# A change to a kernel

A Trainium2 kernel in raw Bass. Each change is traced through the code before it is run; then its result is given, and at the end why.

## The inputs

From the reference program:

~~~python
kernel_name = 'mk_prb_d1_jaxref_r8_83dc16'
~~~

The reference program's inputs, by name, type and shape:

~~~text
L0_attn_hidden_states: float32 [4, 1024, 256]
L0_attn_w_q: float32 [256, 256]
L0_attn_w_k: float32 [256, 256]
L0_attn_w_v: float32 [256, 256]
L0_attn_w_o: float32 [256, 256]
L0_attn_eg_w1: float32 [64, 256]
L0_attn_eg_b1: float32 [64]
L0_attn_eg_w2: float32 [1, 64]
L0_attn_eg_b2: float32 [1]
L0_attn_memory_gate: float32 [16]
L0_attn_fine_memories: float32 [4, 16, 16, 16]
L0_attn_fine_memory_norms: float32 [4, 16, 16]
L0_ffn_gate_weight: float32 [8, 256]
L0_ffn_w_gate: float32 [8, 176, 256]
L0_ffn_w_up: float32 [8, 176, 256]
L0_ffn_w_down: float32 [8, 256, 176]
L0_ffn_sw_gate: float32 [352, 256]
L0_ffn_sw_up: float32 [352, 256]
L0_ffn_sw_down: float32 [256, 352]
~~~

## The kernel

This version passes the check below. Parts that the changes do not touch are left out, as marked.

~~~python
import numpy as np
import concourse.bass as bass
from concourse import mybir
from contextlib import ExitStack
F32 = mybir.dt.float32
F32R = mybir.dt.float32r
BF16 = mybir.dt.bfloat16
I32 = mybir.dt.int32
ALU = mybir.AluOpType
ACT = mybir.ActivationFunctionType
AX = mybir.AxisListType
P = 128
B, SEQ, H = 4, 1024, 256
T = B * SEQ
NTA = T // P
NT = SEQ // P
NS = 2
ST = SEQ // NS
TS = ST // P
KC = H // P
NH, HD, NM = 16, 16, 4
HH = NH // KC
HE = HD + 1
E, F, FS = 8, 176, 352
TOP = 2
FC = F // 2
G1 = H // 4
EPS = 1e-6
LN_EPS = 1e-5
NP = NH // 2
PP = NP // KC
# ... lines 32 to 34 left out
WN = CC + 2 * (NM + 1)
BP = 512 // WN
NB3 = -(-NP // BP)
SF = (P, P, FS - 2 * P)
# ... lines 39 to 44 stand in the diff
WQKV = KC * 3 * H
W_PIECE, Q_PIECE = WUP // B, WQKV // B
D_PIECE = E * 2 * H // B
def places(nc, scope):
    def sb(name, shape, dt=F32):
        return scope.enter_context(nc.sbuf_tensor(name, shape, dt))
    def bank(name):
        return scope.enter_context(nc.psum_tensor(name, [P, 512], F32))
    def sem(name):
        return scope.enter_context(nc.semaphore(name))
# ... lines 55 to 59 left out
def chain(eng, done, before=0):
    links = [0]
    def link(ins):
        links[0] += 1
# ... lines 64 to 70 stand in the diff
        x_in = [sb(f"x_in{u}", [P, NT, H]) for u in range(2)]
        xn = [sb(f"xn{u}", [P, NT, H]) for u in range(2)]
# ... lines 73 to 75 left out
        sd = [sb(f"sd{i}", [P, len(SF), H], F32R) for i in range(2)]
        stage_w = sb("stage_w", [P, W_PIECE + Q_PIECE])
        stage_d = sb("stage_d", [FC, D_PIECE])
# ... lines 79 to 86 stand in the diff
        ln_eps, half_neg, neg = sb("ln_eps", [P, NT]), sb("half_neg", [P, NT]), sb("neg", [P, NT])
        varp, rstd, shift = sb("varp", [P, NT]), sb("rstd", [P, NT]), sb("shift", [P, NT])
        logit = sb("logit", [P, NT, E])
        r_b, r_c = sb("r_b", [P, NT, E]), sb("r_c", [P, NT, E])
        r_s = sb("r_s", [P, TOP, NT, E])
        r_m = sb("r_m", [P, 4, NT])
        mask = sb("mask", [P, NT + 1, E], BF16)
# ... lines 94 to 105 stand in the diff
            taken[buffer] += size
            return part if m is None else part.rearrange("p (n m) -> p n m", m=m)
# ... lines 108 to 111 left out
        blk_first, blk_e, start = (carve("w", NI) for _ in range(3))
# ... lines 113 to 116 left out
        exs = silu[:, 0, 0:TOP * NTA * E].rearrange("p (k t e) -> p k t e", k=TOP, e=E)
        moved = hf[:, 0, 0:TOP * NTA * E].rearrange("p (t e) -> p t e", e=E)
        ps_a = [bank(f"t_a{i}") for i in range(2)]
        ps_g = [bank(f"t_g{i}") for i in range(2)]
        ps_u = [bank(f"t_u{i}") for i in range(2)]
# ... lines 122 to 130 stand in the diff
        s_g, s_u, s_silu, s_gu, s_hh, s_hl, s_y, s_base = (
            sem("t_g"), sem("t_u"), sem("t_silu"), sem("t_gu"), sem("t_hh"), sem("t_hl"), sem("t_y"),
            sem("t_base"))
        s_lgT, s_lg, s_mask, s_pre, s_pos, s_slot = (
            sem("t_lgT"), sem("t_lg"), sem("t_mask"), sem("t_pre"), sem("t_pos"), sem("t_slot"))
        s_tab, s_exp = sem("t_tab"), sem("t_exp")
        s_wh, s_wl, s_dve, s_pool = sem("t_wh"), sem("t_wl"), sem("t_dve"), sem("t_pool")
        POOL_LINKS = 3
        NB = NS * len(SF)
        per_batch = [
            (s_stage, 48), (s_bst[0], 16), (s_bst[1], 16), (s_mv, 1),
# ... lines 142 to 148 stand in the diff
        st_g = flat[0][:, 0:n_g].rearrange("p (k n) -> p k n", k=KC)
        st_u = flat[0][:, n_g:n_g + n_u].rearrange("p (k n) -> p k n", k=KC)
        st_d = flat[1][:, 0:len(SF) * H].rearrange("p (f n) -> p f n", f=len(SF))
# ... lines 152 to 161 left out
        def _(sp):
            def tokens(u, index):
                sp.dma_start(x_in[u][:, :, :], x_tok[bass.ds(index, 1), :, :, :]
                             .rearrange("b p t c -> p (b t) c")).then_inc(s_x[u], 16)
            sp.wait_ge(s_x[0], 16)
            tokens(0, 0)
            sp.dma_start(st_g, d["sg_t"].rearrange("(k p) n -> p k n", p=P)).then_inc(s_sw, 16)
            sp.dma_start(st_u, d["su_t"].rearrange("(k p) n -> p k n", p=P)).then_inc(s_sw, 16)
# ... lines 170 to 181 stand in the diff
                                 ).then_inc(s_stage, 16)
                    sp.dma_start(stage_w[:, W_PIECE:], d["w_qkv"][:, bass.ds((b - 2) * Q_PIECE, Q_PIECE)]
                                 ).then_inc(s_stage, 16)
                    sp.dma_start(stage_d[:, :], d["wd_all"][:, bass.ds((b - 2) * D_PIECE, D_PIECE)]
                                 ).then_inc(s_stage, 16)
                    sp.wait_ge(s_xn, b * NT + NT)
                    sp.dma_start(xn_d[bass.ds(b - 2, 1), :, :, :].rearrange("b p t c -> p (b t) c"),
                                 xn[u][:, :, :]).then_inc(s_xst[u], 16)
# ... lines 190 to 200 stand in the diff
        @block.tensor
        def _(pe):
            pe.wait_ge(s_pro, 1)
# ... lines 204 to 209 stand in the diff
                    for s in range(NS):
                        pe.wait_ge(s_xn, b * NT + (s + 1) * TS)
                        for kc in range(KC):
                            if s:
                                pe.wait_ge(s_xl, b * NS * KC + kc + 1)
                            else:
                                pe.wait_ge(s_lg, b * NS)
                            for j in range(TS):
                                mm = pe.transpose(ps_a[kc][:, j * P:(j + 1) * P],
                                                  xn[u][:, s * TS + j, kc * P:(kc + 1) * P],
                                                  c["ident"][:, :])
                            mm.then_inc(s_xT, 1)
                    def hidden(k):
# ... lines 223 to 225 left out
                        if k % len(SF) == 0:
                            pe.wait_ge(s_xl, b * NS * KC + (s + 1) * KC)
                        pe.wait_ge(s_silu, b * NB + k - 1)
                        if k == 0:
                            pe.wait_ge(s_pos, b)
                        for kc in range(KC):
                            mm = three(pe, ps_g[k % 2][0:rows, :],
                                       [sg[i][:, kc, f * P:f * P + rows] for i in range(2)],
                                       [xT[i][:, kc, sup] for i in range(2)], kc == 0, kc == KC - 1)
                        mm.then_inc(s_g, 1)
                        rows = SF[f]
                        pe.wait_ge(s_gu, b * NB + k - 1)
                        for kc in range(KC):
                            mm = three(pe, ps_u[k % 2][0:rows, :],
                                       [su[i][:, kc, f * P:f * P + rows] for i in range(2)],
                                       [xT[i][:, kc, sup] for i in range(2)], kc == 0, kc == KC - 1)
                        mm.then_inc(s_u, 1)
                    def logits(s):
                        pe.wait_ge(s_silu, b * NB + s * len(SF) + 1)
                        pe.wait_ge(s_xl, b * NS * KC + KC + s + 1)
                        if s:
# ... lines 247 to 253 stand in the diff
                    def down(s):
                        pe.wait_ge(s_hl, b * NB + (s + 1) * len(SF))
# ... lines 256 to 261 stand in the diff
                                           [sd[i][0:SF[f], f, :] for i in range(2)],
                                           f == 0, f == len(SF) - 1)
                            if j % 2:
                                mm.then_inc(s_y, 1)
                    hidden(0)
# ... lines 267 to 274 stand in the diff
                    down(1)
                    pe.wait_ge(s_mask, b + 1)
                    pe.wait_ge(s_silu, b * NB + NB)
                    pe.matmul(ps_g[0][:, 0:(NT + 1) * E], before_bf[:, :],
                              mask[:, :, :], start=True, stop=False)
                    for i in range(NT):
                        mm = pe.matmul(ps_g[0][:, (i + 1) * E:(NT + 1) * E], ones_bf[:, :],
# ... lines 282 to 287 stand in the diff
                act.dma_start(to, source).then_inc(c["s_load"], 16)
# ... lines 289 to 293 left out
            def normed(b, u, stored):
                act.wait_ge(s_rstd, b + 1)
                act.wait_ge(s_xst[u], stored)
# ... lines 297 to 301 left out
            with act.Fori(0, B // 2) as it:
                for u in range(2):
                    b = it * 2 + (2 + u)
                    for s in range(NS):
                        for kc in range(KC):
                            act.wait_ge(s_xT, b * NS * KC + s * KC + kc + 1)
                            act.activation(xT[0][:, kc, s * ST:(s + 1) * ST], ps_a[kc][:, :],
                                           ACT.Copy).then_inc(s_xh, 1)
                    def silu_of(k):
                        s, f = k // len(SF), SF_ORDER[k % len(SF)]
                        act.wait_ge(s_g, b * NB + k + 1)
                        act.wait_ge(s_gu, b * NB + k - 1)
# ... lines 314 to 320 stand in the diff
                        s, f = k // len(SF), SF_ORDER[k % len(SF)]
                        act.wait_ge(s_gu, b * NB + k + 1)
                        act.wait_ge(s_y, b * 2 * NS + 2 * s)
                        act.activation(hT[0][0:SF[f], f, :], hf[0:SF[f], k % 2, :], ACT.Copy).then_inc(s_hh, 1)
                    def logits_out(s):
                        act.wait_ge(s_lgT, b * NS + s + 1)
                        act.wait_ge(s_slot, b)
# ... lines 328 to 338 left out
                    act.wait_ge(s_stage, b * 48 + 48)
                    for part, st, size in pieces:
                        act.activation(w[part][0][:, bass.ds((b - 2) * size, size)], st, ACT.Copy).then_inc(s_wh, 1)
# ... lines 342 to 347 left out
                    normed(b + 1, 1 - u, (it + 1 + u) * 16)
            act.wait_ge(s_slot, B + 2)
            act.wait_ge(s_wl, (B + 2) * 3)
# ... lines 351 to 357 stand in the diff
            dve.memset(ln_eps[:, :], LN_EPS)
            dve.memset(neg[:, :], -1.0)
            dve.memset(half_neg[:, :], -0.5).then_inc(s_neg, 1)
            def norm_stats(b, u, loaded):
                dve.wait_ge(s_x[u], loaded)
                dve.wait_ge(s_xn, b * NT)
                for t in range(NT):
                    ins = dve.bn_stats(stats[:, t, :], x_in[u][:, t, :])
                ins.then_inc(s_st, 1)
                dve.wait_ge(s_st, b + 1)
                dve.memset(tick[:, :], 0.0)
                for t in range(NT):
                    ins = dve.bn_aggr(meanvar[:, t, :], stats[:, t, :])
                ins.then_inc(s_mv, 1)
            norm_stats(2, 0, 32)
            dve.wait_ge(c["s_load"], c["n_load"] * 16)
            dve.tensor_copy(before_bf[:, :], c["before"][:, :]).then_inc(s_pro, 1)
# ... lines 375 to 380 stand in the diff
                    link, links = chain(dve, s_dve, b * TOKEN_LINKS)
                    for s in range(NS):
                        for kc in range(KC):
                            sup = slice(s * ST, (s + 1) * ST)
                            dve.wait_ge(s_xh, b * NS * KC + s * KC + kc + 1)
                            dve.tensor_tensor(xT[1][:, kc, sup], ps_a[kc][:, :],
                                              xT[0][:, kc, sup].bitcast(F32), ALU.subtract).then_inc(s_xl, 1)
                    def rows_of(k):
                        f = SF_ORDER[k % len(SF)]
                        dve.wait_ge(s_silu, b * NB + k + 1)
                        dve.wait_ge(s_u, b * NB + k + 1)
                        dve.wait_ge(s_hl, b * NB + k - 1)
                        dve.tensor_tensor(hf[0:SF[f], k % 2, :], ps_u[k % 2][0:SF[f], :],
                                          silu[0:SF[f], k % 2, :], ALU.mult).then_inc(s_gu, 1)
                    def low(k):
                        f = SF_ORDER[k % len(SF)]
                        dve.wait_ge(s_hh, b * NB + k + 1)
                        dve.tensor_tensor(hT[1][0:SF[f], f, :], hf[0:SF[f], k % 2, :],
                                          hT[0][0:SF[f], f, :].bitcast(F32), ALU.subtract).then_inc(s_hl, 1)
# ... lines 400 to 417 stand in the diff
                        dve.tensor_tensor(w[part][1][:, at], st, w[part][0][:, at].bitcast(F32),
                                          ALU.subtract).then_inc(s_wl, 1)
                    low(4)
                    rows_of(5)
                    low(5)
# ... lines 423 to 454 left out
                    link(dve.tensor_tensor(pos[:, :, :], pos[:, :, :],
                                           c["region"][:, :].unsqueeze(1).broadcast_to([P, NT, E]), ALU.add))
                    dve.tensor_tensor(r_b[:, :, :], r_s[:, 0, :, :], pos[:, :, :], ALU.mult)
                    link(dve.tensor_tensor(r_c[:, :, :], r_s[:, 1, :, :], pos[:, :, :], ALU.mult))
                    dve.tensor_reduce(slot_f[:, 0, :], r_b[:, :, :], AX.X, ALU.add)
                    link(dve.tensor_reduce(slot_f[:, 1, :], r_c[:, :, :], AX.X, ALU.add))
# ... lines 461 to 475 stand in the diff
            link(dve.tensor_copy(count_i[:, :], count_f[:, :]))
            link(dve.tensor_scalar(count_i[:, :], count_i[:, :], 7, None, ALU.logical_shift_right))
# ... lines 478 to 487 left out
            link(dve.tensor_tensor(tmp[:, :, :], oh[:, :, :], per_block(first[:, 0:E]), ALU.mult))
            link(dve.tensor_reduce(blk_first[:, :], tmp[:, :, :], AX.X, ALU.add))
# ... lines 490 to 497 stand in the diff
            digit = [e_f[:, j:j + (passes - 1) * UNROLL + 1:UNROLL] for j in range(UNROLL + 2)]
            link(dve.tensor_copy(pack[:, :], digit[UNROLL + 1]))
            for j in reversed(range(UNROLL + 1)):
# ... lines 501 to 506 stand in the diff
                                   shift_e[:, :].unsqueeze(1).broadcast_to([P, TOP * NTA, E]), ALU.mult))
# ... lines 508 to 510 left out
            link(dve.tensor_scalar(moved_s[:, :], moved_s[:, :], float(2 * P), None, ALU.add))
# ... lines 512 to 523 left out
        def _(pool):
# ... lines 525 to 528 left out
            pool.wait_ge(s_neg, 1)
            def scale_and_shift(b):
                link, links = chain(pool, s_pool, b * POOL_LINKS)
                pool.wait_ge(s_mv, b + 1)
                link(pool.tensor_tensor(varp[:, :], meanvar[:, :, 1], ln_eps[:, :], ALU.add))
# ... lines 534 to 555 stand in the diff
        sb, bank, sem = places(nc, scope)
        xg = [sb(f"xg{i}", [P, H]) for i in range(UNROLL)]
        g_i = [sb(f"g_i{i}", [P, 1], I32) for i in range(UNROLL)]
        xb = [[sb(f"xb{q}{i}", [P, KC, P], F32R) for i in range(2)] for q in range(2)]
        silu = [sb(f"silu2{q}", [P, F]) for q in range(2)]
# ... lines 561 to 565 left out
        ps_h = [bank(f"e_h{q}") for q in range(2)]
        ps_y = [bank(f"e_y{q}") for q in range(2)]
        s_tab, s_init = sem("e_tab"), sem("e_init")
# ... lines 569 to 602 stand in the diff
            sp.wait_ge(s_y, SLOTS + 3)
            sp.dma_start(grouped_y[SLOTS:SLOTS + 1, :, :].rearrange("i p c -> p (i c)"), y_sb[0][:, :]
# ... lines 605 to 612 stand in the diff
                for kc in range(KC):
                    mm = pe.transpose(ps_x[q][:, kc * P:(kc + 1) * P], xg[j_buf][:, kc * P:(kc + 1) * P],
                                      c["ident"][:, :])
                mm.then_inc(s_xT, 1)
            pe.wait_ge(s_init, 1)
            for j in range(2):
                pe.wait_ge(s_ga[j], 16)
                transposed(j, j)
            def down(at_dn, n, q):
                pe.wait_ge(s_hl, n - 1)
                pe.wait_ge(s_y, n - 3)
                for f in range(2):
                    cols = bass.ds(at_dn + f * H, H)
                    mm = three(pe, ps_y[q][:, 0:H], [hb[q][i][:, f, :] for i in range(2)],
                               [w["wd"][i][:, cols] for i in range(2)], f == 0, f == 1)
                mm.then_inc(s_dn, 1)
            with pe.Fori(0, SLOTS // UNROLL) as it:
# ... lines 630 to 633 left out
                at = [columns(-2), columns(-1), columns(0)]
                for u in range(UNROLL):
# ... lines 636 to 638 left out
                    pe.wait_ge(s_xl, n + 1)
                    pe.wait_ge(s_h, n - 1)
                    for kc in range(KC):
                        cols = bass.ds(at_up + kc * E * 2 * F, 2 * F)
                        mm = three(pe, ps_up[q][:, 0:2 * F], [xb[q][i][:, kc, :] for i in range(2)],
# ... lines 644 to 651 left out
                    for f in range(2):
                        mm = pe.transpose(ps_h[o][0:FC, f * P:(f + 1) * P], h_sb[o][:, f * FC:(f + 1) * FC],
                                          c["ident"][:, :])
                    mm.then_inc(s_hT, 1)
            word = pe.value_load(c["pack"][0:1, SLOTS // UNROLL:SLOTS // UNROLL + 1],
                                 min_val=0, max_val=E ** (UNROLL + 2) - 1)
# ... lines 658 to 680 left out
        def _(dve):
# ... lines 682 to 684 left out
            for i in range(2):
                ins = (dve.tensor_scalar(hb[0][i][:, :, :], c["ident"][0:FC, :].unsqueeze(1).broadcast_to([FC, 2, P]),
                                       0.0, None, ALU.mult))
            ins.then_inc(s_init, 1)
            for j in range(2):
                dve.wait_ge(s_xh, 5 + j)
                dve.tensor_tensor(xb[j][1][:, :, :], ps_x[j][:, 0:H].rearrange("p (k n) -> p k n", k=KC),
                                  xb[j][0][:, :, :].bitcast(F32), ALU.subtract).then_inc(s_xl, 1)
            def result(n, q, stored):
                dve.wait_ge(s_dn, n - 1)
                dve.wait_ge(s_yst[q], stored)
                dve.tensor_copy(y_sb[q][:, :], ps_y[q][:, 0:H]).then_inc(s_y, 1)
            with dve.Fori(0, SLOTS // UNROLL) as it:
                for u in range(UNROLL):
                    n = it * UNROLL + (u + 4)
                    q, o = u % 2, (u - 1) % 2
                    dve.wait_ge(s_silu, n + 1)
                    dve.wait_ge(s_hT, n - 1)
                    dve.tensor_tensor(h_sb[q][:, :], ps_up[q][:, F:2 * F], silu[q][:, :],
                                      ALU.mult).then_inc(s_h, 1)
                    dve.wait_ge(s_xh, n + 3)
                    dve.tensor_tensor(xb[q][1][:, :, :], ps_x[q][:, 0:H].rearrange("p (k n) -> p k n", k=KC),
                                      xb[q][0][:, :, :].bitcast(F32), ALU.subtract).then_inc(s_xl, 1)
# ... lines 708 to 711 left out
            result(SLOTS + 4, 0, SLOTS * 8 + 16)
        @block.gpsimd
        def _(pool):
            for signal, count in start_at:
# ... lines 716 to 724 stand in the diff
                                        bass.IndirectOffsetOnAxis(ap=g_i[buf][:, :], axis=0)
                                        ).then_inc(s_ga[buf], 16)
# ... lines 727 to 738 stand in the diff
    fill = {t: [] for t in range(NT)}
# ... lines 740 to 777 left out
NR = 8
RING = [x for x in ATT_ORDER if x[0] not in ("weights", "split", "fine")]
TURN = {use: n for n, use in enumerate(RING)}
def attention_phase(nc, d, c, w):
    with ExitStack() as scope:
        sb, bank_, sem = places(nc, scope)
        x_in = c["x_in"]
# ... lines 785 to 813 left out
        prod, part = sb("prod", [P, NP, NM, 2 * HD]), sb("part", [P, NP, 2, 2 * HD])
# ... lines 815 to 827 left out
        s_dve, s_pool = sem("a_dve"), sem("a_pool")
        s_tick, s_qtot = sem("a_tick"), sem("a_qtot")
        s_ga = [sem(f"a_ga{i}") for i in range(4)]
        s_x = c["s_x"]
# ... lines 832 to 837 left out
        s_xh, s_xl, s_v = sem("a_xh"), sem("a_xl"), sem("a_v")
        s_elu, s_elu_used, s_sq, s_sk = sem("a_elu"), sem("a_elu_used"), sem("a_sq"), sem("a_sk")
        s_ph, s_pl, s_st = ({what: sem(f"a_{n}_{what}") for what in ("q", "k")} for n in ("ph", "pl", "st"))
        s_first = {what: sem(f"a_first_{what}") for what in ("q", "k")}
        s_with = sem("a_with")
        s_mem, s_zero = sem("a_mem"), sem("a_zero")
# ... lines 844 to 849 left out
        DVE_LINKS, POOL_LINKS = 78, 25
# ... lines 851 to 885 left out
        def use_bank(pe, b, item, items):
# ... lines 887 to 893 left out
            for k, bb in before:
# ... lines 895 to 897 left out
                at = read_count(bb + off, name, m, j)
# ... lines 899 to 924 left out
        def _(sp):
            def fetch(b):
                sp.dma_start(x_in[:, :, :], x_src[bass.ds(b - 1, 1), :, :, :].rearrange("b p t c -> p (b t) c")
                             ).then_inc(s_x, 16)
# ... lines 929 to 963 left out
        def _(pe):
            pe.wait_ge(s_ones, 1)
            for m in range(KC):
                mm = pe.matmul(ring[NR - 1][:, 0:NM], ones[:, :], c["norms"][:, m, :],
# ... lines 968 to 970 left out
            def walk(b, items):
                for item in items:
# ... lines 973 to 978 left out
                    if what == "xT":
                        pe.wait_ge(s_x, bb * 16 + 16)
                        for i in range(TS):
                            mm = pe.transpose(ps[:, i * P:(i + 1) * P],
                                              x_in[:, n * TS + i, j * P:(j + 1) * P], c["ident"][:, :])
                    elif what in ("q", "k"):
                        pe.wait_ge(s_xl, bb * NS * KC + (n + 1) * KC)
                        for kc in range(KC):
                            at = kc * 3 * H + (what == "k") * H + j * P
                            mm = three(pe, ps[:, :], [w["wqkv"][i][:, at:at + P] for i in range(2)],
# ... lines 989 to 1133 left out
        def _(dve):
# ... lines 1135 to 1177 left out
            def walk(b, items):
                link, links = chain(dve, s_dve, b * DVE_LINKS)
                for what, off, n, j in items:
# ... lines 1181 to 1200 left out
                    elif what in ("q", "k"):
# ... lines 1202 to 1216 left out
                        if (what, n, j) == ("q", NS - 1, KC - 1):
                            dve.tensor_tensor(qtot[:, :], qsum[:, :, 0], qsum[:, :, 1], ALU.add).then_inc(s_qtot, 1)
                            dve.wait_ge(s_qtot, bb + 1)
                            for m in range(KC):
                                ins = dve.tensor_scalar(qmean[:, m, :], ones[:, :], qtot[:, m:m + 1], 1.0 / SEQ,
# ... lines 1222 to 1291 left out
                    elif what == "state":
# ... lines 1293 to 1298 left out
                        ins = dve.tensor_tensor(kv[:, :, :].rearrange("p k (h e) -> p k h e", e=HE),
# ... lines 1300 to 1309 left out
                    elif what == "fine":
                        if j == 0:
                            dve.wait_ge(s_att, b * NT + t)
                        half = slice(j * PP, (j + 1) * PP)
# ... lines 1314 to 1324 left out
        def _(pool):
# ... lines 1326 to 1336 left out
            def walk(b, items):
# ... lines 1338 to 1345 left out
                def fetch(t):
                    pool.wait_ge(s_tick, b * NT + t)
                    pool.tensor_tensor(tick_a[:, :], c["lane"][:, :], c["lane"][:, :],
                                       ALU.add).then_inc(s_tick, 1)
                    for k in range(TOP):
                        pool.indirect_dma_start(
                            yg[t % 4][:, k, :], None, d["grouped_y"],
                            bass.IndirectOffsetOnAxis(ap=from_b[:, k, t:t + 1], axis=0)).then_inc(s_ga[t % 4], 16)
# ... lines 1354 to 1374 left out
                assert links[0] == POOL_LINKS, links[0]
            over_batches(pool, walk)
def build(nc, d):
    with ExitStack() as scope:
# ... lines 1379 to 1387 stand in the diff
                loads.append((t[:, :, :], d[name].rearrange("(k p) n -> p k n", p=P)))
# ... lines 1389 to 1391 left out
        c["from"], c["cw"] = sb("from_row", [P, TOP, NTA], I32), sb("cw", [P, TOP, NTA])
        c["x_in"], c["s_x"] = sb("xn_in", [P, NT, H]), sem("a_x")
        w = {"wqkv": [sb(f"wqkv{i}", [P, WQKV], F32R) for i in range(2)]}
        with ExitStack() as experts:
# ... lines 1396 to 1401 stand in the diff
            tokens_phase(nc, d, c, w)
            experts_phase(nc, d, c, w)
        attention_phase(nc, d, c, w)
def kernel(**inputs):
# ... lines 1406 to 1408 left out
    part = np.arange(P)
# ... lines 1410 to 1416 left out
    arrays = {
# ... lines 1418 to 1436 left out
        "causal": np.triu(np.ones((P, P), np.float32)),
        "hi_of": np.stack([(part // 64 == k) & (part // HD % 4 < 2) for k in range(2)], 1).astype(np.float32),
        "lo_of": np.stack([(part // 64 == k) & (part // HD % 4 == 2) for k in range(2)], 1).astype(np.float32),
        "same_head": (part[:, None] // HD == np.arange(HH)[None, :]).astype(np.float32),
# ... lines 1441 to 1454 stand in the diff
    build(nc, d)
    r = _run(nc, [{"in_" + k: v for k, v in arrays.items()}], core_ids=[0])
    return r.results[0]["out"].reshape(B, SEQ, H)
~~~

## The check

Each version is built for the chip and then run in the instruction-level simulator with its race detector on. The run must end, and the outputs must be finite and agree with the reference within bounds. A version can fail by a data race, a semaphore race, a deadlock, NaN or inf, wrong values, a read of memory that it has not written, or a refusal by the build. The simulator fills memory that was never written with NaN and refuses most reads of bytes that still belong to an earlier tile. The race detector takes semaphore waits and drains, with what follows from them, as order. Queue order serves between TensorE's matmuls and transposes, except in the row-tile case below; on another engine it does not order a compute instruction's write after an earlier compute instruction's read, whatever the distance. It also counts as data races, when nothing orders them, two engines on one PSUM bank and 32-partition quadrant, reads included; two matmuls from different row tiles of one tiling mode into one bank and quadrant; and two Pool instructions in which different Q7 cores both read or both write the same 16 partitions, the cores being counted from each operand's start partition. A wait on an engine's compute instruction covers its earlier compute instructions. Most reads of SBUF or PSUM bytes last written under another tensor's name are refused, padding included.

## Change 1, to the kernel above

~~~diff
--- before.py
+++ after.py
@@ -39,6 +39,8 @@
 SF_ORDER = (2, 0, 1)
 NBLK = TOP * T // P + E - 1
 UNROLL = 4
+COLS = E * T // P
+HALF = TOP * NT // 2
 SLOTS = -(-(NBLK + 1) // UNROLL) * UNROLL
 NI = SLOTS + 8
 WUP = KC * E * 2 * F
@@ -64,7 +66,7 @@
         ins.then_inc(done, 1)
         eng.wait_ge(done, before + links[0])
     return link, links
-TOKEN_LINKS = 15
+TOKEN_LINKS = 17
 def tokens_phase(nc, d, c, w):
     with ExitStack() as scope:
         sb, bank, sem = places(nc, scope)
@@ -79,8 +81,7 @@
         silu = sb("silu1", [P, 2, ST])
         hf = sb("hf", [P, 2, ST])
         hT = [sb(f"hT{i}", [P, len(SF), ST], F32R) for i in range(2)]
-        base_sb = c["x_in"][:, :, :].rearrange("p (s t) c -> p s t c", s=NS)
-        logitT = sb("logitT", [P, ST])
+        base_sb = [t[:, :, :].rearrange("p (s t) c -> p s t c", s=NS) for t in x_in]
         stats = sb("stats", [P, NT, 6])
         meanvar = sb("meanvar", [P, NT, 2])
         tick, tick_p, tick_s = sb("tick", [P, 1]), sb("tick_p", [P, 1]), sb("tick_s1", [P, 1])
@@ -94,12 +95,16 @@
         ones_bf, before_bf = sb("ones_bf", [P, P], BF16), sb("before_bf", [P, P], BF16)
         pos = sb("pos", [P, NT, E])
         slot_f = sb("slot_f", [P, TOP, NT])
-        number = [sb(f"number{u}", [P, NT], I32) for u in range(2)]
-        zeros = sb("zeros", [P, E * T // P], I32)
-        slot_i = [sb(f"slot_i{u}", [P, TOP, NT], I32) for u in range(2)]
+        tile_b = sb("tile_b", [P, NT])
+        slot_i = sb("slot_i", [P, TOP * NT], I32)
+        slot_col, slot_row = sb("slot_col", [P, TOP * NT], I32), sb("slot_row", [P, TOP * NT], I32)
+        at_col, at_row = sb("at_col", [P, TOP * NT]), sb("at_row", [P, TOP * NT])
+        spare = c["x_in"][:, :, :].rearrange("p t c -> p (t c)").bitcast(BF16)
+        in_row = spare[:, 0:HALF * 2 * P].rearrange("p (i r n) -> p i r n", i=HALF, r=2)
+        in_col = spare[:, HALF * 2 * P:HALF * (2 * P + COLS)].rearrange("p (i n) -> p i n", i=HALF)
         count_i = sb("count_i", [P, E], I32)
         taken = {"x": 0, "w": 0}
-        old = {"x": x_in[1][:, :, :].rearrange("p t n -> p (t n)"), "w": stage_w[:, :]}
+        old = {"x": xn[1][:, :, :].rearrange("p t n -> p (t n)"), "w": stage_w[:, :]}
         def carve(buffer, n, m=None):
             size = n * (m or 1)
             part = old[buffer][:, taken[buffer]:taken[buffer] + size]
@@ -122,9 +127,9 @@
         ps_y = [bank(f"t_y{i}") for i in range(2)]
         s_const, s_sw, s_swh, s_swl, s_pro = (
             sem("t_const"), sem("t_sw"), sem("t_swh"), sem("t_swl"), sem("t_pro"))
-        s_stage, s_tick, s_zero, s_listed, s_neg = (
-            sem("t_stage"), sem("t_tick"), sem("t_zero"), sem("t_listed"), sem("t_neg"))
-        s_x, s_xst, s_sc = ([sem(f"t_{n}{u}") for u in range(2)] for n in ("x", "xst", "sc"))
+        s_stage, s_tick, s_neg = sem("t_stage"), sem("t_tick"), sem("t_neg")
+        s_hot, s_put, s_list = sem("t_hot"), sem("t_put"), sem("t_list")
+        s_x, s_xst = ([sem(f"t_{n}{u}") for u in range(2)] for n in ("x", "xst"))
         s_bst = [sem(f"t_bst{s}") for s in range(NS)]
         s_st, s_mv, s_rstd, s_xn = sem("t_st"), sem("t_mv"), sem("t_rstd"), sem("t_xn")
         s_xT, s_xh, s_xl = sem("t_xT"), sem("t_xh"), sem("t_xl")
@@ -142,7 +147,7 @@
             (s_rstd, 1), (s_xn, NT), (s_xT, NS * KC), (s_xh, NS * KC), (s_xl, NS * KC), (s_g, NB),
             (s_u, NB), (s_silu, NB), (s_gu, NB), (s_hh, NB), (s_hl, NB), (s_y, 2 * NS), (s_base, 2 * NS),
             (s_lgT, NS), (s_lg, NS), (s_mask, 1), (s_pre, 1), (s_pos, 1), (s_slot, 1), (s_wh, 3),
-            (s_wl, 3), (s_st, 1), (s_tick, 1), (s_dve, TOKEN_LINKS), (s_pool, POOL_LINKS)]
+            (s_wl, 3), (s_st, 1), (s_tick, 2), (s_hot, 2), (s_put, 1), (s_list, 1), (s_dve, TOKEN_LINKS), (s_pool, POOL_LINKS)]
         per_pass = [(s[u], n) for s, n in ((s_x, 16), (s_xst, 16)) for u in range(2)]
         flat = [xn[u][:, :, :].rearrange("p t n -> p (t n)") for u in range(2)]
         n_g, n_u = KC * (FS + E), KC * FS
@@ -170,12 +175,11 @@
             sp.dma_start(st_d[:, 0:2, :], d["sd_t"][0:2 * P, :].rearrange("(f p) n -> p f n", p=P)
                          ).then_inc(s_sw, 16)
             sp.dma_start(st_d[0:SF[2], 2, :], d["sd_t"][2 * P:FS, :]).then_inc(s_sw, 16)
-            sp.wait_ge(s_zero, 1)
-            sp.dma_start(d["lists"].rearrange("(p n) c -> p (n c)", p=P), zeros[:, :]).then_inc(s_listed, 16)
             with sp.Fori(0, B // 2) as it:
                 for u in range(2):
                     b = it * 2 + (2 + u)
-                    sp.wait_ge(s_base, b * 2 * NS)
+                    for s in range(NS):
+                        sp.wait_ge(s_bst[s], b * 16)
                     tokens(1 - u, (b - 1) % B)
                     sp.wait_ge(s_wl, b * 3)
                     sp.dma_start(stage_w[:, 0:W_PIECE], d["w_up"][:, bass.ds((b - 2) * W_PIECE, W_PIECE)]
@@ -190,11 +194,10 @@
                     for s in range(NS):
                         sp.wait_ge(s_base, b * 2 * NS + 2 * (s + 1))
                         sp.dma_start(base_d[bass.ds((b - 2) * NS + s, 1), :, :, :]
-                                     .rearrange("s p t c -> p (s t) c"), base_sb[:, s, :, :]
+                                     .rearrange("s p t c -> p (s t) c"), base_sb[u][:, s, :, :]
                                      ).then_inc(s_bst[s], 16)
             for u in range(2):
                 sp.wait_ge(s_xst[u], (B // 2 + 1) * 16)
-                sp.wait_ge(s_sc[u], B // 2 * 16 * TOP * NT)
             for s in range(NS):
                 sp.wait_ge(s_bst[s], (B + 2) * 16)
             sp.wait_ge(c["s_load"], c["n_load"] * 16)
@@ -204,6 +207,13 @@
             pe.wait_ge(s_swl, len(shared))
             pe.wait_ge(s_swh, len(shared))
             pe.wait_ge(c["s_load"], c["n_load"] * 16)
+            def put(b, half):
+                pe.wait_ge(s_hot, b * 2 + half + 1)
+                for i in range(HALF):
+                    for part in range(2):
+                        mm = pe.matmul(ps_y[half][:, 0:COLS], in_row[:, i, part, :], in_col[:, i, :],
+                                       start=(i == 0 and part == 0), stop=(i == HALF - 1 and part == 1))
+                mm.then_inc(s_put, 1)
             with pe.Fori(0, B // 2) as it:
                 for u in range(2):
                     b = it * 2 + (2 + u)
@@ -247,7 +257,7 @@
                             pe.wait_ge(s_lg, b * NS + s)
                         for j in range(TS):
                             mm = pe.matmul(ps_a[s][:, j * E:(j + 1) * E],
-                                           logitT[SF[2]:SF[2] + E, j * P:(j + 1) * P],
+                                           silu[SF[2]:SF[2] + E, s, j * P:(j + 1) * P],
                                            c["ident"][SF[2]:SF[2] + E, SF[2]:SF[2] + E],
                                            start=True, stop=True)
                         mm.then_inc(s_lgT, 1)
@@ -256,6 +266,8 @@
                         for j in range(TS):
                             if j % 2 == 0:
                                 pe.wait_ge(s_base, b * 2 * NS + 2 * s + j // 2 - 1)
+                                if s == 0:
+                                    pe.wait_ge(s_list, (b - 1) * 2 + j // 2 + 1)
                             for f in range(len(SF)):
                                 mm = three(pe, ps_y[j // 2][:, (j % 2) * H:(j % 2 + 1) * H],
                                            [hT[i][0:SF[f], f, j * P:(j + 1) * P] for i in range(2)],
@@ -267,8 +279,10 @@
                     hidden(1)
                     logits(0)
                     hidden(2)
+                    put(b - 1, 0)
                     hidden(3)
                     hidden(4)
+                    put(b - 1, 1)
                     logits(1)
                     down(0)
                     hidden(5)
@@ -282,6 +296,9 @@
                                        mask[:, i, :].unsqueeze(1).broadcast_to([P, NT - i, E]),
                                        start=False, stop=(i == NT - 1))
                     mm.then_inc(s_pre, 1)
+            pe.wait_ge(s_base, (B + 2) * 2 * NS)
+            for half in range(2):
+                put(B + 1, half)
         @block.scalar
         def _(act):
             for to, source in c["loads"]:
@@ -314,7 +331,7 @@
                         ins = act.activation(silu[0:SF[f], k % 2, :], ps_g[k % 2][0:SF[f], :], ACT.Silu)
                         if f == 2:
                             act.wait_ge(s_lgT, b * NS + s)
-                            ins = act.activation(logitT[SF[2]:SF[2] + E, :],
+                            ins = act.activation(silu[SF[2]:SF[2] + E, k % 2, :],
                                                  ps_g[k % 2][SF[2]:SF[2] + E, :], ACT.Copy)
                         ins.then_inc(s_silu, 1)
                     def high(k):
@@ -351,7 +368,8 @@
             act.activation(ex[:, :, :], c["dist"][:, :, :], ACT.Exp).then_inc(s_exp, 1)
         @block.vector
         def _(dve):
-            dve.memset(zeros[:, :], 0).then_inc(s_zero, 1)
+            dve.memset(c["lists"][:, :], 0)
+            dve.memset(c["x_in"][:, :, :], 0.0)
             dve.memset(ones_bf[:, :], 1.0)
             dve.memset(mask[:, NT, :], 0.0)
             dve.memset(c["run"][:, :], 0.0)
@@ -375,6 +393,10 @@
             for n, (st, parts) in enumerate(shared):
                 dve.wait_ge(s_swh, n + 1)
                 dve.tensor_tensor(parts[1], st, parts[0].bitcast(F32), ALU.subtract).then_inc(s_swl, 1)
+            def listed(b, half):
+                dve.wait_ge(s_put, b * 2 + half + 1)
+                dve.wait_ge(s_list, b * 2 + half)
+                dve.tensor_tensor(c["lists"][:, :], ps_y[half][:, 0:COLS], c["lists"][:, :], ALU.add).then_inc(s_list, 1)
             with dve.Fori(0, B // 2) as it:
                 for u in range(2):
                     b = it * 2 + (2 + u)
@@ -400,18 +422,22 @@
                     def residual(s):
                         for j in range(2):
                             dve.wait_ge(s_y, b * 2 * NS + 2 * s + j + 1)
-                            dve.wait_ge(s_bst[s], b * 16)
                             t = s * TS + 2 * j
-                            dve.tensor_tensor(base_sb[:, s, 2 * j:2 * j + 2, :],
+                            dve.tensor_tensor(base_sb[u][:, s, 2 * j:2 * j + 2, :],
                                               ps_y[j][:, :].rearrange("p (t n) -> p t n", n=H),
                                               x_in[u][:, t:t + 2, :], ALU.add).then_inc(s_base, 1)
                     rows_of(0)
                     rows_of(1)
                     low(0)
+                    rows_of(2)
+                    low(1)
                     norm_stats(b + 1, 1 - u, it * 16 + (32 + 16 * u))
-                    for k in range(2, 5):
-                        rows_of(k)
-                        low(k - 1)
+                    listed(b - 1, 0)
+                    rows_of(3)
+                    low(2)
+                    rows_of(4)
+                    listed(b - 1, 1)
+                    low(3)
                     for n, (part, st, size) in enumerate(pieces):
                         at = bass.ds((b - 2) * size, size)
                         dve.wait_ge(s_wh, b * 3 + n + 1)
@@ -461,15 +487,20 @@
                     dve.tensor_copy(c["slots"][:, :, bass.ds((b - 2) * NT, NT)], slot_f[:, :, :])
                     for k in range(TOP):
                         dve.tensor_copy(c["picks"][:, k, bass.ds((b - 2) * NT, NT), :], r_s[:, k, :, :])
-                    dve.wait_ge(s_sc[u], it * 16 * TOP * NT)
-                    dve.tensor_copy(number[u][:, :], c["number"][:, bass.ds((b - 2) * NT, NT)])
-                    dve.tensor_copy(slot_i[u][:, :, :], slot_f[:, :, :]).then_inc(s_slot, 1)
+                    link(dve.tensor_copy(slot_i[:, :], slot_f[:, :, :].rearrange("p k t -> p (k t)")))
+                    dve.tensor_scalar(slot_col[:, :], slot_i[:, :], 7, None, ALU.logical_shift_right)
+                    link(dve.tensor_scalar(slot_row[:, :], slot_i[:, :], P - 1, None, ALU.bitwise_and))
+                    dve.wait_ge(s_hot, b * 2)
+                    dve.tensor_copy(tile_b[:, :], c["tile_at"][:, bass.ds((b - 2) * NT, NT)])
+                    dve.tensor_copy(at_col[:, :], slot_col[:, :])
+                    dve.tensor_copy(at_row[:, :], slot_row[:, :]).then_inc(s_slot, 1)
                     assert links[0] == TOKEN_LINKS, links[0]
             link, links = chain(dve, s_tab)
             dve.wait_ge(s_slot, B + 2)
             dve.wait_ge(s_base, (B + 2) * 2 * NS)
             dve.wait_ge(s_wl, (B + 2) * 3)
             dve.wait_ge(s_hl, (B + 2) * NB)
+            dve.wait_ge(s_xst[1], (B // 2 + 1) * 16)
             def per_block(x):
                 return x.unsqueeze(1).broadcast_to([P, NI, E])
             link(dve.tensor_scalar(count_f[:, :], c["run"][:, :], float(P - 1), None, ALU.add))
@@ -490,8 +521,7 @@
             link(dve.tensor_reduce(blk_e[:, :], ge[:, :, :], AX.X, ALU.add))
             link(dve.tensor_scalar(blk_e[:, :], blk_e[:, :], -1.0, None, ALU.add))
             link(dve.tensor_tensor(start[:, :], blk[:, :], blk_first[:, :], ALU.subtract))
-            link(dve.tensor_scalar(start[:, :], start[:, :], float(P), None, ALU.mult))
-            link(dve.scalar_tensor_tensor(start[:, :], blk_e[:, :], float(T), start[:, :], ALU.mult, ALU.add))
+            link(dve.scalar_tensor_tensor(start[:, :], blk_e[:, :], float(T // P), start[:, :], ALU.mult, ALU.add))
             link(dve.memset(e_f[:, 0:2], 0.0))
             link(dve.tensor_copy(e_f[:, 2:NI + 2], blk_e[:, :]))
             passes = NI // UNROLL
@@ -501,6 +531,9 @@
                 link(dve.scalar_tensor_tensor(pack[:, :], pack[:, :], float(E), digit[j], ALU.mult, ALU.add))
             link(dve.tensor_copy(c["pack"][:, :], pack[:, :]))
             link(dve.tensor_copy(c["start"][:, :], start[:, :]))
+            listed(B + 1, 0)
+            listed(B + 1, 1)
+            dve.wait_ge(s_list, (B + 2) * 2)
             link(dve.scalar_tensor_tensor(shift_e[:, :], first[:, 0:E], float(P), c["region"][:, :],
                                           ALU.mult, ALU.subtract))
             link(dve.tensor_tensor(moved[:, :, :], c["picks"][:, :, :, :].rearrange("p k t e -> p (k t) e"),
@@ -534,22 +567,27 @@
                 link(pool.tensor_tensor(rstd[:, :], varp[:, :], half_neg[:, :], ALU.pow))
                 link(pool.tensor_tensor(shift[:, :], meanvar[:, :, 0], neg[:, :], ALU.mult))
                 pool.tensor_tensor(shift[:, :], shift[:, :], rstd[:, :], ALU.mult).then_inc(s_rstd, 1)
+            def one_hot(b, half):
+                pool.wait_ge(s_put, b * 2 + half)
+                pool.wait_ge(s_tick, b * 2 + half)
+                pool.tensor_tensor(tick_p[:, :], c["lane"][:, :], c["lane"][:, :], ALU.add).then_inc(s_tick, 1)
+                for i in range(HALF):
+                    n = half * HALF + i
+                    for part, value in enumerate((c["lane"][:, 0:1], tile_b[:, i:i + 1])):
+                        pool.tensor_scalar(in_row[:, i, part, :], c["iota"][:, 0:P], at_row[:, n:n + 1], value,
+                                           ALU.is_equal, ALU.mult)
+                    ins = pool.tensor_scalar(in_col[:, i, :], c["iota"][:, :], at_col[:, n:n + 1], None,
+                                             ALU.is_equal)
+                ins.then_inc(s_hot, 1)
             scale_and_shift(2)
-            pool.wait_ge(s_listed, 16)
             with pool.Fori(0, B // 2) as it:
                 for u in range(2):
                     b = it * 2 + (2 + u)
                     scale_and_shift(b + 1)
                     pool.wait_ge(s_slot, b + 1)
                     pool.wait_ge(c["s_load"], c["n_load"] * 16)
-                    pool.wait_ge(s_tick, b)
-                    pool.tensor_tensor(tick_p[:, :], c["lane"][:, :], c["lane"][:, :],
-                                       ALU.add).then_inc(s_tick, 1)
-                    for t in range(NT):
-                        for k in range(TOP):
-                            pool.indirect_dma_start(
-                                d["lists"], bass.IndirectOffsetOnAxis(ap=slot_i[u][:, k, t:t + 1], axis=0),
-                                number[u][:, t:t + 1], None).then_inc(s_sc[u], 16)
+                    for half in range(2):
+                        one_hot(b, half)
 TABLE_LINKS = 0
 def experts_phase(nc, d, c, w):
     with ExitStack() as scope:
@@ -569,34 +607,23 @@
         tick_s = sb("tick_s", [P, 1])
         tick_e = sb("tick_e", [P, 1])
         s_ga = [sem(f"e_ga{i}") for i in range(UNROLL)]
-        s_tick = sem("e_tick")
-        s_gi = [sem(f"e_gi{i}") for i in range(UNROLL)]
+        s_tick, s_gi = sem("e_tick"), sem("e_gi")
         s_xT, s_xh, s_xl = sem("e_xT"), sem("e_xh"), sem("e_xl")
         s_up, s_silu, s_h, s_hT, s_hh, s_hl = (
             sem("e_up"), sem("e_silu"), sem("e_h"), sem("e_hT"), sem("e_hh"), sem("e_hl"))
         s_dn, s_y, s_yst = sem("e_dn"), sem("e_y"), [sem(f"e_yst{q}") for q in range(2)]
-        start_at = [(s_tick, 4), (s_xT, 4), (s_xh, 4), (s_xl, 4), (s_up, 4), (s_silu, 4), (s_h, 4),
+        start_at = [(s_tick, 4), (s_gi, 4), (s_xT, 4), (s_xh, 4), (s_xl, 4), (s_up, 4), (s_silu, 4), (s_h, 4),
                     (s_hT, 3), (s_hh, 3), (s_hl, 3), (s_dn, 2), (s_y, 2)]
         grouped_y = d["grouped_y"].rearrange("(i p) c -> i p c", p=P)
         block = scope.enter_context(nc.Block())
         @block.sync
         def _(sp):
-            def numbers(j, buf):
-                at = sp.value_load(c["start"][0:1, j], min_val=0, max_val=E * T - P)
-                sp.dma_start(g_i[buf][:, :], d["lists"][bass.ds(at, P), :]).then_inc(s_gi[buf], 16)
-            for j in range(UNROLL):
-                numbers(slice(j, j + 1), j)
-            for j in range(UNROLL, UNROLL + 2):
-                sp.wait_ge(s_ga[j % UNROLL], 16)
-                numbers(slice(j, j + 1), j % UNROLL)
             sp.dma_start(c["x_in"][:, :, :], d["xn"][0:NT * P, :].rearrange("(t p) c -> p t c", p=P)
                          ).then_inc(c["s_x"], 16)
             with sp.Fori(0, SLOTS // UNROLL) as it:
                 for u in range(UNROLL):
                     n = it * UNROLL + (u + 4)
                     q = u % 2
-                    sp.wait_ge(s_ga[(u + 2) % UNROLL], it * 16 + (16 if u < 2 else 32))
-                    numbers(bass.ds(n + 2, 1), (u + 2) % UNROLL)
                     sp.wait_ge(s_y, n - 1)
                     sp.dma_start(grouped_y[bass.ds(n - 4, 1), :, :].rearrange("i p c -> p (i c)"),
                                  y_sb[q][:, :]).then_inc(s_yst[q], 16)
@@ -605,8 +632,6 @@
                          ).then_inc(s_yst[0], 16)
             for q in range(2):
                 sp.wait_ge(s_yst[q], 16 + 8 * SLOTS + (16 if q == 0 else 0))
-            for i in range(UNROLL):
-                sp.wait_ge(s_gi[i], 16 * (SLOTS // UNROLL + 1 + (i < 2)))
         @block.tensor
         def _(pe):
             def transposed(j_buf, q):
@@ -716,9 +741,11 @@
                 pool.sem_inc(signal, count)
             for signal in s_yst:
                 pool.sem_inc(signal, 16)
-            def fetch(buf, seen, loaded):
-                pool.wait_ge(s_gi[buf], loaded)
+            def fetch(j, buf, seen):
+                at = pool.value_load(c["start"][0:1, j], min_val=0, max_val=COLS - 1)
                 pool.wait_ge(s_tick, seen - 1)
+                pool.tensor_copy(g_i[buf][:, :], c["lists"][:, bass.ds(at, 1)]).then_inc(s_gi, 1)
+                pool.wait_ge(s_gi, seen)
                 pool.tensor_tensor(tick_e[:, :], c["lane"][:, :], c["lane"][:, :],
                                    ALU.add).then_inc(s_tick, 1)
                 pool.indirect_dma_start(xg[buf][:, :], None, d["xn"],
@@ -727,12 +754,12 @@
             for j in range(UNROLL + 1):
                 if j == UNROLL:
                     pool.wait_ge(s_xT, 5)
-                fetch(j % UNROLL, 5 + j, 16 + 16 * (j // UNROLL))
+                fetch(slice(j, j + 1), j % UNROLL, 5 + j)
             with pool.Fori(0, SLOTS // UNROLL) as it:
                 for u in range(UNROLL):
                     n = it * UNROLL + (u + 4)
                     pool.wait_ge(s_xT, n + 2)
-                    fetch((u + 1) % UNROLL, n + 6, it * 16 + (32 if u < UNROLL - 1 else 48))
+                    fetch(bass.ds(n + 1, 1), (u + 1) % UNROLL, n + 6)
             for i in range(UNROLL):
                 pool.wait_ge(s_ga[i], 16 * (SLOTS // UNROLL + 1 + (i < 1)))
 def attention_order():
@@ -1379,9 +1406,8 @@
         sb, _, sem = places(nc, scope)
         c = {name: sb(name, list(shape)) for name, shape in (
             ("ident", (P, P)), ("before", (P, P)), ("causal", (P, P)), ("same_head", (P, HH)), ("hi_of", (P, 2)), ("lo_of", (P, 2)), ("rank_e", (P, E)), ("region", (P, E)), ("blk_row", (P, NI)),
-            ("lane", (P, 1)), ("wo", (P, KC, H)), ("w1", (P, KC, G1)), ("b1", (G1, 1)), ("w2", (G1, 1)),
+            ("lane", (P, 1)), ("tile_at", (P, NTA)), ("iota", (P, COLS)), ("wo", (P, KC, H)), ("w1", (P, KC, G1)), ("b1", (G1, 1)), ("w2", (G1, 1)),
             ("b2", (P, 1)), ("gate", (P, NH)), ("norms", (P, KC, NM)))}
-        c["number"] = sb("number", [P, NTA], I32)
         loads = []
         for name, t in c.items():
             if len(t.shape) == 3:
@@ -1396,6 +1422,7 @@
             sb, _, _ = places(nc, experts)
             c["picks"], c["dist"] = sb("picks", [P, TOP, NTA, E]), sb("dist", [P, NTA, E])
             c["slots"], c["run"] = sb("slots", [P, TOP, NTA]), sb("run", [P, E])
+            c["lists"] = sb("lists", [P, COLS], I32)
             c["start"], c["pack"] = sb("start_i", [P, NI], I32), sb("pack_i", [P, NI // UNROLL], I32)
             w["wb"] = [sb(f"wb{i}", [P, WUP], F32R) for i in range(2)]
             w["wd"] = [sb(f"wd{i}", [FC, E * 2 * H], F32R) for i in range(2)]
@@ -1441,14 +1468,14 @@
         "rank_e": np.broadcast_to(np.arange(E, 0, -1).astype(np.float32), (P, E)),
         "region": np.broadcast_to((np.arange(E) * T).astype(np.float32), (P, E)),
         "blk_row": np.broadcast_to(np.arange(NI).astype(np.float32), (P, NI)),
-        "number": (np.arange(NTA)[None, :] * P + part[:, None]).astype(np.int32),
+        "tile_at": np.broadcast_to((np.arange(NTA) * P).astype(np.float32), (P, NTA)),
+        "iota": np.broadcast_to(np.arange(COLS).astype(np.float32), (P, COLS)),
         "lane": part.astype(np.float32).reshape(P, 1),
     }
     nc = _bacc.Bacc("TRN2", target_bir_lowering=False, num_devices=1)
     arrays = {k: np.ascontiguousarray(v) for k, v in arrays.items()}
     d = {k: nc.dram_tensor("in_" + k, v.shape, mybir.dt.from_np(v.dtype), kind="ExternalInput").ap()
          for k, v in arrays.items()}
-    d["lists"] = nc.dram_tensor("d_lists", (E * T, 1), I32, kind="Internal").ap()
     for name, rows in (("xn", T), ("base", T), ("grouped_y", (SLOTS + 1) * P)):
         d[name] = nc.dram_tensor("d_" + name, (rows, H), F32, kind="Internal").ap()
     d["out"] = nc.dram_tensor("out", (T, H), F32, kind="ExternalOutput").ap()
~~~

### Trace

1. The hunks in order.
 - Constants: `COLS` = 8·4096/128 = 256 and `HALF` = 8.
 - `TOKEN_LINKS` goes from 15 to 17.
 - `base_sb` becomes views of `x_in[u]`, and `logitT` goes.
 - `tile_b`, `slot_col`, `slot_row`, `at_col`, `at_row` are new, and `slot_i` becomes one tensor. `in_row` and `in_col` are bf16 views of `c["x_in"]`. The "x" scratch moves to `xn[1]`.
 - Semaphores `s_hot`, `s_put`, `s_list` come in; `s_zero`, `s_listed`, `s_sc` go. Per batch, `s_tick` is 2, `s_hot` 2, `s_put` 1, `s_list` 1.
 - SP: token loads wait on `s_bst`.
 - PE: `put` into `ps_y[half]`, logits read from `silu`, `down(0)` waits on `s_list`.
 - ACT: logits go to `silu` rows 96..103.
 - DVE: memsets, `listed`, a moved `norm_stats`, slot splitting, `start` in columns, a wait on `s_xst[1]`.
 - Pool: `one_hot` replaces the scatter.
 - Experts: `fetch` copies a list column into `g_i`; SP's `numbers` goes.
 - Tables: `tile_at`, `iota`, SBUF `lists`.

2. Size of the view. `c["x_in"]` has 8·256 fp32 = 4096 bf16. `in_row` takes 8·2·128 = 2048 and `in_col` runs from 2048 to 8·512 = 4096, so the fit is exact. The first reader is `put(1, 0)` in trip b=2. `dve.memset(c["x_in"]...)` precedes the `s_pro` increment on DVE and PE waits for `s_pro`, so zeros are read.

3. Start values. `per_batch` shows `s_put` and `s_list` at 1, yet each rises by 2 per batch. Is that a miscount? Starting values are two batches' worth, as waits such as `s_bst[s], b * 16` at b=2 need 32. So `s_put` and `s_list` start at 2. The loop calls `put(b - 1, ·)`, so b=2 executes batch 1: `put(1,0)` waits for `s_hot` ≥ 3 (it is 4) and raises `s_put` to 3, exactly what `listed(1,0)` awaits. After b=5, `s_put` is 10, and `put(5,0)`, `put(5,1)` make 12. `dve.wait_ge(s_list, (B + 2) * 2)` asks 12. The 1s are right.

4. Pool against PE. `one_hot(2,0)` waits for `s_put` ≥ 4, the end of `put(1,1)`, and makes `s_hot` 5; `put(2,0)` needs 5. `one_hot(2,1)` needs `s_put` ≥ 5, then makes 6; `put(2,1)` needs 6. Both halves share one buffer, and the put wait closes the overwrite. `s_tick` starts at 4 and moves 4→5→6. DVE rewrites `at_row`, `at_col`, `tile_b` in b=3 after `s_hot` ≥ 6, so Pool's reads are over.

5. Can the cycle lock? In trip b=3 Pool is held in `one_hot(2,1)` until PE passes `hidden(2)` and `put(2,0)`. `hidden(2)` needs `s_gu` ≥ 3·6+1, from `rows_of(0)`, which needs nothing from Pool in this trip (`scale_and_shift(3)` ran before `one_hot(2,0)`). DVE does rows 0, 1, low 0, rows 2, low 1, stats, then `listed(2,0)`. PE's `hidden(4)` needs `s_gu` ≥ b·6+3, given by `rows_of(2)`, ahead of `listed`. `rows_of(4)` precedes `listed(2,1)`, and PE has issued `hidden(4)` before `put(2,1)`. `low(3)` needs `high(3)`, which waits for `down(0)`; `down(0)` needs `low(2)` and both `listed`, all earlier on DVE. The visible waits close. Parts of ACT's call order are left out; the row/low order around them is unchanged.

6. PSUM `ps_y`. Does `put(b-1,0)` overwrite a bank that `residual(1)` of batch b-1 still reads? `hidden(2)` waited on `rows_of(0)` of batch b, later on DVE's stream than that residual, and a wait on a compute instruction covers its engine's earlier compute instructions. `listed` reads after `s_put`, and `down(0)` waits for `s_list` ≥ (b-1)·2+1, then +2, one per bank. In between, PE's second put writes only `ps_y[1]`. After the loop `pe.wait_ge(s_base, (B + 2) * 2 * NS)` covers the last residual. `start` only on the first of the 16 matmuls clears the bank's bits, as the Trainium skill's PSUM page requires.

7. Logits in `silu`. SF_ORDER puts f=2 at k=0 and k=3, so k%2 is 0 and 1, matching index `s`. `silu_of(2)` (f=1, 128 rows, buffer 0) overwrites rows 96..103. It waits for `s_g` of `hidden(2)`, issued after `logits(0)` on PE; matmuls complete in order per the TensorE page. `silu_of(5)` overwrites buffer 1 after `hidden(5)`, which follows `logits(1)`. `rows_of(0)` and `rows_of(3)` read only rows 0..95. Partition start 96 is a legal row tile.

8. In-place residual. Output and input are the same elements of `x_in[u]`. ACT's normalising reads of batch b are finished: `norm_stats(b+1)` waits for `s_xn` ≥ (b+1)·8 earlier on DVE. The load into `x_in[1-u]` waits for both base stores of batch b-1 (b=2: 32, the start value; b=3: 48). Those stores waited on `s_base`. SP's final wait covers the store of `x_in[1]`.

9. Scratch in `xn[1]`: the last pass's `xn_d` store is covered by `s_xst[1]` ≥ 48 (16+2·16), PE's transposes by `s_base`. The extra `normed(6)` writes `xn[0]`, since 1-u is 0.

10. Arithmetic. n = k·8+t, so half is k and i is t, and `tile_b[:, i:i+1]` is the right tile. The values are `lane` ≤ 127 and 128·tile ≤ 3968 = 31·128, both exact in bf16. The matmul gives `lists[row, col]` with row = slot&127, col = slot>>7, one token per slot. Can a token leak into untouched entries? They add 0, so padding stays token 0. `start` becomes 32·e plus block offset, the old value divided by 128, and its maximum 255 is the old E·T-P over 128.

11. Link count: two new `link` calls, for `slot_i` and `slot_row`, make 17. The second wait also covers `slot_col`. `at_col` and `at_row` precede `s_slot`'s increment. `listed` has one PSUM input and one SBUF int32 input, and writes int32 into SBUF; values under 4096 are exact in the fp32 datapath. Each Pool instruction starts at partition 0 and stays in SBUF; its two pointer scalars are both fp32.

12. Experts. `s_gi` starts at 4, the first `fetch` has seen=5, and the copy makes 5. Is `g_i[buf]` rewritten while the old gather reads it? For block 4, `s_xT` ≥ 5 follows PE's wait on `s_ga[0]`. For n=4, block 5 into buffer 1 needs `s_xT` ≥ 6, after `s_ga[1]`. Last trip n=75 reads `start` at 76 < 80. The DMA follows the wait on `s_gi`, so the offsets have landed. `lists` and `start` come from the previous block.

13. Space: the token phase gives up 3264 bytes and adds 352 plus 2048 of shared tables and `lists`. Experts gain about 2 KiB and attention 1 KiB; the total cannot be formed.

14. Weighing. No visible fault remains. The riskiest new access is `put` writing `ps_y` between residuals, closed by `hidden(2)`'s `pe.wait_ge(s_gu, b * NB + k - 1)` going in and `pe.wait_ge(s_list, ...)` in `down(0)` going out. Remaining doubt lies in the omitted ACT order and the SBUF total. The forecast is a pass.

Verdict before the run: it passes the check (chance of passing: 84 in 100).

### Result

The version passed the check.

## Why change 1 passed

A near version read memory that it had not written, or went out of bounds:

~~~text
RuntimeError: Attempt to read data for sbuf tensor xn_in (id: 27) accessed memory that's uninitialized
~~~

From that version to this one (the hunks that bear on the fault; 7 others are left out):

~~~diff
--- before.py
+++ after.py
@@ -147,5 +148,5 @@
             (s_u, NB), (s_silu, NB), (s_gu, NB), (s_hh, NB), (s_hl, NB), (s_y, 2 * NS), (s_base, 2 * NS),
             (s_lgT, NS), (s_lg, NS), (s_mask, 1), (s_pre, 1), (s_pos, 1), (s_slot, 1), (s_wh, 3),
-            (s_wl, 3), (s_st, 1), (s_hot, 2), (s_put, 2), (s_list, 2), (s_dve, TOKEN_LINKS), (s_pool, POOL_LINKS)]
+            (s_wl, 3), (s_st, 1), (s_tick, 2), (s_hot, 2), (s_put, 1), (s_list, 1), (s_dve, TOKEN_LINKS), (s_pool, POOL_LINKS)]
         per_pass = [(s[u], n) for s, n in ((s_x, 16), (s_xst, 16)) for u in range(2)]
         flat = [xn[u][:, :, :].rearrange("p t n -> p (t n)") for u in range(2)]
@@ -369,4 +370,5 @@
         def _(dve):
             dve.memset(c["lists"][:, :], 0)
+            dve.memset(c["x_in"][:, :, :], 0.0)
             dve.memset(ones_bf[:, :], 1.0)
             dve.memset(mask[:, NT, :], 0.0)
~~~

The pass could break most easily in the first trip. At b=2 the PE runs `put(b - 1, 0)`, a put for batch 1 that no `one_hot` ever prepared. `s_hot` starts at 4 and the wait asks only 3, so nothing holds the matmuls back. They read `in_row` and `in_col`, which are bf16 views of `c["x_in"]`, allocated as `xn_in`. `dve.memset(c["x_in"][:, :, :], 0.0)` writes those bytes. It stands before the DVE copy that increments `s_pro`, and the PE begins with `pe.wait_ge(s_pro, 1)`. The zero operands then make `listed(1, ·)` add 0.

The near version lacked that memset, and its message names `xn_in` as read uninitialised. The message gives no instruction; the reader is likely the first put. The deciding rule, that memory must be written before it is read, is stated with the check and in the message.

The near version also began `s_put` and `s_list` one batch too high (4 instead of 2). Then `one_hot(2, 1)`, waiting for `s_put` at 5, would not have waited for `put(2, 0)`, and `listed(1, ·)` would have passed its waits early. Its run stopped on the read, so the effect of that is not run. Here both start at 2 and `put(1, 1)` makes 4.

On a chip. No chip run of this version is shown, and a pass in the simulator leaves that open.

The trace in hindsight. The forecast was right. Step 2 decided it: it found that `put(1, 0)` reads `c["x_in"]` before any one-hot write and closed that with the memset and `s_pro`. Step 3 checked the start value 2 that the near version had wrong. Step 3 took the start values from waits such as `s_bst[s], b * 16`, since the initialising lines are left out. Step 5 rested on ACT's left-out call order, and step 13 on a space total that cannot be formed; the pass settles both doubts for the build and the simulator. Step 14 named the `ps_y` reuse as the riskiest access, while the near version failed at the access of step 2.

To carry over. When a software-pipelined loop consumes the previous batch's buffer, check that the first trip's dummy consumer reads bytes written under that tensor's name, with an ordered wait. Check too that each semaphore's start value equals what the dummy trip's waits assume.
